# A change to a kernel

A Trainium2 kernel in raw Bass. Each change is traced through the code before it is run; then its result is given, and at the end why.

## The inputs

From the reference program:

~~~python
kernel_name = 'mk_xattn_ffn_d2_seqx_r8_4cc5ed'
~~~

The reference program's inputs, by name, type and shape:

~~~text
x: float32 [32, 128, 128]
ctx_1024: float32 [32, 128, 128]
mask_BxSxS2_ik1: int32 [32, 128, 128]
L0_xattn_Wq: float32 [128, 128]
L0_xattn_Wk: float32 [128, 128]
L0_xattn_Wv: float32 [128, 128]
L0_xattn_Wo: float32 [128, 128]
L0_ffn_W1: float32 [512, 128]
L0_ffn_b1: float32 [512]
L0_ffn_W2: float32 [128, 512]
L0_ffn_b2: float32 [128]
L1_xattn_Wq: float32 [128, 128]
L1_xattn_bq: float32 [128]
L1_xattn_Wk: float32 [32, 128]
L1_xattn_bk: float32 [32]
L1_xattn_Wv: float32 [32, 128]
L1_xattn_bv: float32 [32]
L1_xattn_Wo: float32 [128, 128]
L1_xattn_bo: float32 [128]
L1_xattn_ln_g: float32 [128]
L1_xattn_ln_b: float32 [128]
L1_ffn_wg_red: float32 [16, 128]
L1_ffn_wg: float32 [8, 16]
L1_ffn_w1: float32 [8, 128, 512]
L1_ffn_b1: float32 [8, 512]
L1_ffn_w2: float32 [8, 512, 128]
L1_ffn_b2: float32 [8, 128]
~~~

## The kernel

This version passes the check below. Parts that the changes do not touch are left out, as marked.

~~~python
from contextlib import ExitStack
from functools import partial
import numpy as np
import concourse.bass as bass
from concourse import mybir
ALU = mybir.AluOpType
ACT = mybir.ActivationFunctionType
AX = mybir.AxisListType
F32 = mybir.dt.float32
BF16 = mybir.dt.bfloat16
F16 = mybir.dt.float16
I32 = mybir.dt.int32
B, S, D = 32, 128, 128
HEADS, DK = 16, 8
# ... lines 15 to 20 left out
PAIR = 2 * S
PAIRS = B // 2
BODY = 6
AHEAD = 8
START = -4
EARLY = 8
NB = (B - AHEAD) // BODY
QSLOT = (0, 0, 1, 0, 1, 2)
KSLOT = (0, 1, 0, 2, 1, 0)
SLOTS = len(QSLOT)
FIRST_SLOTS, LAST_SLOTS = (0, 2), (1, 4, 3, 5)
ONES = float(np.uint32(0x3F803F80).view(np.float32))
STRIDE = 8
MAXROW = SLOTS
TILE = 64
# ... lines 36 to 42 stand in the diff
RW = 2 * D + 4
SCORE_AT, TOKEN_AT = 2 * D, 2 * D + 1
TOKENS = B * S
BLOCKS = B + EXPERTS - 1
# ... lines 47 to 52 left out
def build(nc, a, out):
    ctx = ExitStack()
    with ctx:
        def sb(name, shape, dt=F32):
            return ctx.enter_context(nc.sbuf_tensor(name, shape, dt))
        sems = {}
        def sem(name):
            if name not in sems:
                sems[name] = ctx.enter_context(nc.semaphore(name))
            return sems[name]
        def count(value):
            return max(value, 0) if isinstance(value, int) else value
        SCORE = ctx.enter_context(nc.psum_tensor("score", [128, 2, 512], F32))
        SCORET = ctx.enter_context(nc.psum_tensor("scoreT", [128, 2, 512], F32))
        bank = [SCORE[:, 0, :], SCORE[:, 1, :], SCORET[:, 0, :], SCORET[:, 1, :]]
        bank += [ctx.enter_context(nc.psum_tensor(f"bank{i}", [128, 512], F32)) for i in range(4, 8)]
        PVOUT = bank[4]
        MAXT = bank[7][:, 264:328].bitcast(BF16)
        XNT, VAL = bank[5][:, 0:PAIR], bank[5][:, PAIR:2 * PAIR]
        HEADED = bank[4][:, PAIR:PAIR + HEADS * HALF]
        QK = bank[6]
# ... lines 74 to 77 left out
        XR = sb("XR", [128, B, RW])
        X = XR[:, :, D:2 * D]
        LX = XR[:, :, D - EXPERTS:2 * D]
        LOGITS = XR[:, :, D - EXPERTS:D]
        eye = sb("eye", [128, 128])
        eyeb = sb("eyeb", [128, 128], BF16)
# ... lines 84 to 87 left out
        cosT = sb("cosT", [128, 128])
        sinT = sb("sinT", [128, 128])
        W0 = sb("W0", [128, 6, 128])
# ... lines 91 to 116 left out
        xmv = sb("xmv", [128, B, 2])
        xrs = sb("xrs", [128, B])
        powers = sb("powers", [128, 9])
        xn = sb("xn", [128, 2, 128])
# ... lines 121 to 123 left out
        rotA = [sb(f"rotA{i}", [128, PAIR]) for i in range(2)]
        rotB = [sb(f"rotB{i}", [128, PAIR]) for i in range(2)]
        full = [sb(f"full{i}", [128, PAIR]) for i in range(2)]
        rest = [sb(f"rest{i}", [128, PAIR]) for i in range(2)]
        pieces = [sb(f"pieces{i}", [128, 2 * 3, PAIR], BF16) for i in range(3)]
        stack = [sb(f"stack{i}", [128, HEADS // 2, 2, PAIR], BF16) for i in range(3)]
        Qs = [s[:, :, 0, :] for s in stack]
        Ks = [s[:, :, 1, :] for s in stack]
        Vc = sb("Vc", [128, BODY, HEADS * VCOL])
# ... lines 133 to 179 left out
        blank = sb("blank", [128, EXPERTS, RW])
        zero = blank[:, 0, 0:2 * D]
        nothing = blank[:, 0, 0:PAIR // 2].bitcast(BF16)
# ... lines 183 to 185 left out
        base = sb("base", [1, BLOCKS], I32)
        ends = sb("ends", [1, EXPERTS], I32)
        expert = sb("expert", [1, BLOCKS], I32)
        before = sb("before", [128, 128], F16)
        onesh = sb("onesh", [128, 128], F16)
        rows_d = nc.dram_tensor("expert_rows", [(EXPERTS + 1) * REGION, RW], F32, kind="Internal").ap()
# ... lines 192 to 200 stand in the diff
            (W1Q[:], a["W1Q"]), (W1K[:], a["W1K"]), (W1V[:], a["W1V"]),
            (W1X[:, EXPERTS:], a["W1O"]), (W1OT[:], a["W1OT"]), (cols[:, 0:5], a["cols"]),
            (rowsb[:, 0, 0:32], a["bv"].partition_broadcast(128)),
            (rowsb[:, 1, :], a["bo"].partition_broadcast(128)),
            (rowsb[:, 2, :], a["b2"].partition_broadcast(128)),
# ... lines 206 to 211 stand in the diff
            (ME[:, :, FF + FC:], a["M2b"].partition_broadcast(128)),
# ... lines 213 to 219 stand in the diff
        def p_slot(L, k, half):
            return (2 * (L * B + k % BODY) + half) % SLOTS_OF_P
        def both_pieces(b, s):
            q, k = QSLOT[s], 3 + KSLOT[s]
            return pieces[b][:, q:k + 1:k - q, :]
        body = {}
        def run(step, t):
            body["i"] = t // BODY
            step(t, t % BODY)
        def run_early(step, p):
            if isinstance(p, int) and p >= PAIRS - EARLY:
                run(step, p - (PAIRS - EARLY) - AHEAD)
        def body_loop(eng, step, first=-AHEAD, before=None, end=B + 3, nb=NB):
            for t in range(first, BODY):
                if before and t in before:
                    before[t]()
                run(step, t)
            with eng.Fori(1, nb) as i:
                body["i"] = i
                for j in range(BODY):
                    step(i * BODY + j, j)
            for t in range(nb * BODY, end):
                if before and t in before:
                    before[t]()
                run(step, t)
        def body_steps(step, first, end, before=None):
            for t in range(first, end):
                if before and t in before:
                    before[t]()
                run(step, t)
# ... lines 250 to 252 left out
        def pair_loop(eng, step):
            for p in range(2):
                step(p, p)
            with eng.Fori(1, (PAIRS - EARLY) // 2) as i:
                for b in range(2):
# ... lines 258 to 263 stand in the diff
            return not isinstance(p, int) or 0 <= p < PAIRS
        def pair(k):
# ... lines 266 to 270 left out
        def every_block(step, first, end):
            for j in range(first, end):
                step(j, j % TURNS, j // TURNS + 1)
        block = ctx.enter_context(nc.Block())
# ... lines 275 to 282 stand in the diff
            def attention(L):
                T0, P0 = L * B, L * PAIRS
                n_kv = (HEADS, KV1)[L]
                def known(value):
                    return value if isinstance(value, int) else sp.snap(value)
                def load_ctx(k):
                    p, b = pair(k), turn(k)
                    if is_pair(p):
                        read, column = known(p + P0 - 2), known(p * PAIR)
                        sp.wait_ge(sem("v_projected"), count(read))
                        sp.dma_start(ctxT[b][:], ctxd[:, bass.ds(column, PAIR)]).then_inc(sem(f"ctx_loaded{L}{b}"), 16)
# ... lines 294 to 299 left out
                def stack_free(p):
                    read = 4 * P0 if L and isinstance(p, int) and p < 3 else known(4 * (p + P0 - 2))
                    sp.wait_ge(sem("scoresT_ready"), count(read))
                def blank_max(k):
                    p, b = pair(k), turn(k)
                    if is_pair(p):
                        stack_free(p)
                        sp.dma_start(rows_of(Qs[b], MAXROW), nothing).then_inc(sem(f"stacked{L}{b}"), 16)
                def stack_first(k):
                    p, b = pair(k), turn(k)
                    if is_pair(p):
# ... lines 311 to 318 stand in the diff
                    if is_pair(p):
# ... lines 320 to 328 stand in the diff
                    if is_pair(p):
                        slots = slice(k % BODY, k % BODY + 2)
                        sp.wait_ge(sem("mask_made"), known(p + 1))
                        for lo, hi in ((0, TILE), (TILE, 0)):
                            sp.dma_start(swapped[lo:lo + TILE, slots, :], mask[hi:hi + TILE, slots, :]
                                         ).then_inc(sem(f"mask_swapped{b}"), 16)
                def max_rows(t, k):
                    if is_batch(t):
                        sp.wait_ge(sem("negmaxT_ready"), t + T0 + 1)
                        sp.dma_start(rows_of(Qs[turn(k)], MAXROW)[:, :, k % 2 * S:(k % 2 + 1) * S],
                                     negpT[k % 2][:]).then_inc(sem(f"max_rows{L}{k % 2}"), 16)
                def step(t, j):
# ... lines 341 to 350 left out
                    if L and j % 2 == 0:
# ... lines 352 to 368 stand in the diff
            sp.dma_start(rows_d[0:DUMMIES * 128, 0:2 * D].rearrange("(n p) w -> p n w", p=128),
                         zero.unsqueeze(1).broadcast_to([128, DUMMIES, 2 * D])).then_inc(sem("rows_blank"), 16)
            sp.dma_start(rows_d[0:DUMMIES * 128, 2 * D:RW], a["tails"][0:DUMMIES * 128]).then_inc(sem("rows_blank"), 16)
            sp.dma_start(blank[:, :, 2 * D:RW], a["tails"][DUMMIES * 128:].rearrange("(e p) w -> p e w", p=128)
                         ).then_inc(sem("tails_loaded"), 16)
            body_loop(sp, attention(1))
            sp.wait_ge(sem("tails_loaded"), 16)
            sp.wait_ge(sem("ends_ready"), 1)
            for e in range(EXPERTS // 2):
                row = sp.value_load(ends[0:1, e:e + 1], min_val=0, max_val=(EXPERTS + 1) * REGION - 128)
                sp.dma_start(rows_d[bass.ds(row, 128), :], blank[:, e, :]).then_inc(sem("rows_blank"), 16)
# ... lines 380 to 400 left out
        def _(pe):
            pe.wait_ge(sem("first_loaded"), FIRST_LOADED)
            def quantize_sums():
                pe.wait_ge(sem("weights_loaded"), LOADED)
                pe.wait_ge(sem("abs_summed"), 2)
                nc.tensor.matmul(SUMS, ones[:], qred[:], start=True, stop=True).then_inc(sem("abs_total"), 1)
            def attention(L, folds={}):
# ... lines 408 to 416 left out
                        pe.wait_ge(sem("xn_ready"), 2 * (p + P0) + 2)
# ... lines 418 to 431 left out
                                pe.wait_ge(sem("k_rotated"), count(2 * p))
                            else:
                                pe.wait_ge(sem("k_full"), p + P0)
# ... lines 435 to 442 left out
                        pe.wait_ge(sem("k_full"), p + P0)
# ... lines 444 to 448 left out
                def project_k(k, half):
                    p, b = pair(k), turn(k)
                    if is_pair(p) and half <= 1 - L:
                        if half == 0:
                            pe.wait_ge(sem(f"ctx_loaded{L}{b}"), 16 * turns(k))
                            if L == 0 and isinstance(p, int) and p == 0:
                                pass
                            elif L == 0:
                                pe.wait_ge(sem("q_rotated"), 2 * p + 2)
                            else:
                                pe.wait_ge(sem("q_full"), p + P0 + 1)
                                pe.wait_ge(sem("base_read"), p + 1)
                        at = SCORE[:, 0, :] if L == 0 and isinstance(p, int) and p == 0 else QK
                        mm = nc.tensor.matmul(at[:, half * PAIR:(half + 1) * PAIR], W0[:, 3, :] if half else WK, ctxT[b][:],
                                              start=True, stop=True)
                        if half == 1 - L:
                            mm.then_inc(sem("k_projected"), 1)
# ... lines 466 to 486 left out
                def masks_of_scoresT(k):
                    for c in range(2):
                        for r in range(2):
                            at = r ^ c
# ... lines 491 to 542 left out
                def pv(t, half, k):
# ... lines 544 to 550 left out
                    for r in range(2):
                        c = half * 2 + r
                        for i in range(HQ):
                            at = (packed_head(c, i) if L == 0 else c) * VCOL - r * HALF
# ... lines 555 to 584 left out
                        pe.wait_ge(sem("k_full"), pair(k + 5) + P0 + 1)
# ... lines 586 to 609 left out
                def step(t, j):
# ... lines 611 to 615 left out
                    out_transpose(t - 2)
                    if j % 2 == 0:
# ... lines 618 to 630 stand in the diff
                        project_q(j + 7, 0)
                        project_q(j + 7, 1)
# ... lines 633 to 715 left out
            def gate_turn():
                pe.wait_ge(sem("gate_unit"), 5)
                nc.tensor.transpose(FOLD[0:GATE, 0:EXPERTS], wgs[:, 1, :], eye[0:EXPERTS, 0:EXPERTS]).then_inc(sem("gate_T"), 1)
# ... lines 719 to 733 left out
                nc.tensor.matmul(FOLD, ones[:], W1G[:], start=True, stop=True).then_inc(sem("ln_summed"), 1)
            step = attention(0, {B - 8: quantize_sums, B - 6: gate_turn, B - 5: gate_through, B - 4: gate_sums,
# ... lines 736 to 741 stand in the diff
                first_transposes()
                first_up()
            body_loop(pe, step, START, {B + 1: first_products})
            rest()
            body_loop(pe, early, EARLY - AHEAD, {B + 4: counts}, LAST)
            experts()
        @block.scalar
        def _(act):
            act.wait_ge(sem("ones_set"), 1)
            nc.scalar.activation(warm[:], ones[:, 0:1], ACT.Exp).then_inc(sem("warm"), 1)
            def attention(L):
                T0, P0 = L * B, L * PAIRS
                def evac_xnT(k):
                    p = pair(k)
                    if is_pair(p):
                        act.wait_ge(sem("xn_transposed"), p + P0 + 1)
                        act.wait_ge(sem("q_projected"), count(p + P0))
                        nc.scalar.copy(xnT[:], XNT).then_inc(sem("xnT_ready"), 1)
                def whole(k, which):
                    p = pair(k)
                    if is_pair(p):
                        nm = "qk"[which]
                        act.wait_ge(sem(f"{nm}_projected"), p + P0 + 1)
                        act.wait_ge(sem(f"{nm}_pieces"), count(3 * (p + P0)))
                        nc.scalar.activation(full[which][:], QK[:, 0:PAIR], ACT.Identity, bias=cols[:, which:which + 1]
                                             ).then_inc(sem(f"{nm}_full"), 1)
                def high(k, which):
                    p = pair(k)
                    if is_pair(p):
                        nm = "qk"[which]
                        act.wait_ge(sem(f"{nm}_full"), p + P0 + 1)
                        act.wait_ge(sem(f"stacked{L}{turn(k)}"), count(16 * (SLOTS + 1) * (turns(k) - 1)))
                        nc.scalar.copy(pieces[turn(k)][:, 3 * which, :], full[which][:]).then_inc(sem(f"{nm}_high"), 1)
                def values(k):
                    p = pair(k)
                    if is_pair(p):
                        n_kv = (HEADS, KV1)[L]
                        src = VAL.rearrange("p (b n) -> p b n", b=2)[:, :, 0:n_kv * DK]
# ... lines 780 to 784 left out
                def exps(t, half, k):
                    if is_batch(t):
                        act.wait_ge(sem("scoresT_ready"), 2 * (t + T0) + half + 1)
                        act.wait_ge(sem("pv_done"), count(2 * (t + T0) + half - 2))
                        at = 2 * p_slot(L, k, half)
# ... lines 790 to 807 left out
                def normalise(k, tiles):
                    p = pair(k)
                    if is_pair(p):
                        if L == 0:
                            group = next(g for g, (_, end) in enumerate(GROUPS) if 2 * p < end) if isinstance(p, int) else len(GROUPS) - 1
                            act.wait_ge(sem("shifted0"), 2 * group + 2)
                        else:
                            act.wait_ge(sem("shifted1"), p + 1)
                        act.wait_ge(sem("xn_transposed"), count(p + P0))
                        for i in tiles:
                            x = X[:, 2 * p + i, :] if isinstance(p, int) else X[:, bass.ds(p * 2 + i, 1), :].rearrange("p o d -> p (o d)")
                            at = slice(2 * p + i, 2 * p + i + 1) if isinstance(p, int) else bass.ds(p * 2 + i, 1)
                            nc.scalar.activation(xn[:, i, :], x, ACT.Identity, bias=xsh[:, at], scale=xrs[:, at]
                                                 ).then_inc(sem("xn_ready"), 1)
                def normalise_out(k):
                    u, b = pair(k), turn(k)
                    if is_pair(u):
                        act.wait_ge(sem("m_shifted"), u + 1)
                        act.wait_ge(sem("logits_centred"), u + 1)
                        for i in range(2):
                            at = slice(2 * u + i, 2 * u + i + 1) if isinstance(u, int) else bass.ds(u * 2 + i, 1)
                            nc.scalar.activation(ex[:, b, i, :], lg[:, b, i, :], ACT.Exp, scale=mrstd[:, at]).then_inc(sem("gate_exp"), 1)
                        for i in range(2):
                            if isinstance(u, int):
                                y, x, at = XR[:, 2 * u + i, 0:D], X[:, 2 * u + i, :], slice(2 * u + i, 2 * u + i + 1)
                            else:
                                at = bass.ds(u * 2 + i, 1)
                                y = XR[:, at, 0:D].rearrange("p o d -> p (o d)")
                                x = X[:, at, :].rearrange("p o d -> p (o d)")
# ... lines 837 to 843 stand in the diff
                        if j % 2 == 0:
# ... lines 845 to 852 left out
                        evac_xnT(j + 7)
# ... lines 854 to 866 stand in the diff
                        normalise(j + 9, (0, 1))
                return step
            def ffn(early):
                def evac_xnT(p, b):
                    if is_pair(p):
                        act.wait_ge(sem("f_transposed"), p + 1)
                        act.wait_ge(sem("f_up"), count(2 * (p - 1)))
                        nc.scalar.copy(fxnT[:, b, :], bank[b][:, 0:PAIR]).then_inc(sem("f_xnT_ready"), 1)
# ... lines 875 to 885 left out
                def first_evacs():
                    act.wait_ge(sem("weights_loaded"), LOADED)
# ... lines 888 to 893 left out
            def experts():
                def step(j, r, turn):
                    n1, n2 = (r + 1) % TURNS, (r + 2) % TURNS
                    if j + 2 < BLOCKS:
                        act.wait_ge(sem("b_transposed"), count(j + 3))
                        nc.scalar.copy(bxT[n2], bank[0][:, 0:128]).then_inc(sem("b_xT_ready"), 1)
# ... lines 900 to 904 left out
                        ins.then_inc(sem("b_gelu"), 1)
# ... lines 906 to 916 stand in the diff
            rest()
            body_loop(act, early, EARLY - AHEAD, None, LAST, nb=NB - 1)
            act.wait_ge(sem("tails_loaded"), 16)
            act.wait_ge(sem("ends_ready"), 1)
            for e in range(EXPERTS // 2, EXPERTS):
                row = act.value_load(ends[0:1, e:e + 1], min_val=0, max_val=(EXPERTS + 1) * REGION - 128)
                nc.scalar.dma_start(rows_d[bass.ds(row, 128), :], blank[:, e, :]).then_inc(sem("rows_blank"), 16)
            experts()
        @block.gpsimd
        def _(pool):
            nc.gpsimd.memset(powers[:, 0:4], -0.5).then_inc(sem("powers_set"), 1)
            nc.gpsimd.memset(powers[:, 4:5], 0.5).then_inc(sem("powers_set"), 1)
            nc.gpsimd.memset(powers[:, 5:9], LN_EPS).then_inc(sem("powers_set"), 1)
# ... lines 930 to 938 stand in the diff
                nc.gpsimd.tensor_tensor(rs_, mv_[:, :, 1:2].rearrange("p n o -> p (n o)"), powers[:, 5:5 + n], ALU.add).then_inc(sem(name + "_rstd"), 1)
                pool.wait_ge(sem(name + "_rstd"), 2 * index + 1)
                nc.gpsimd.tensor_tensor(rs_, rs_, powers[:, 0:n], ALU.pow).then_inc(sem(name + "_rstd"), 1)
            def x_shift(name, tiles, n, index):
                nc.gpsimd.tensor_tensor(xsd[:, tiles], xmv[:, tiles, 1], powers[:, 5:6].broadcast_to([128, n]), ALU.add
                                        ).then_inc(sem(name + "_rstd"), 1)
                pool.wait_ge(sem(name + "_rstd"), 3 * index + 1)
                nc.gpsimd.tensor_tensor(xrs[:, tiles], xsd[:, tiles], powers[:, 0:1].broadcast_to([128, n]), ALU.pow
                                        ).then_inc(sem(name + "_rstd"), 1)
                pool.wait_ge(sem(name + "_rstd"), 3 * index + 2)
                nc.gpsimd.tensor_tensor(xsh[:, tiles], xmv[:, tiles, 0], xrs[:, tiles], ALU.mult).then_inc(sem(name + "_rstd"), 1)
                pool.wait_ge(sem(name + "_rstd"), 3 * index + 3)
                nc.gpsimd.tensor_tensor(xsh[:, tiles], zero[:, 0:n], xsh[:, tiles], ALU.subtract).then_inc(sem(name), 2)
            def x_deviation(tiles, index):
                pool.wait_ge(sem("shifted1_rstd"), 3 * index + 2)
                nc.gpsimd.tensor_tensor(xsd[:, tiles], xsd[:, tiles], xrs[:, tiles], ALU.mult).then_inc(sem("x_deviated"), 2)
            def x_group(g):
                lo, end = GROUPS[g]
                pool.wait_ge(sem("x0_stats"), 2 * end)
                x_shift("shifted0", slice(lo, end), end - lo, g)
            def attention(L):
# ... lines 960 to 962 left out
                def whole(k, which):
                    p = pair(k)
                    if is_pair(p) and not by_vector(p, which):
                        nm = "qk"[which]
                        pool.wait_ge(sem(f"{nm}_rotated"), 2 * p + 2)
                        pool.wait_ge(sem(f"{nm}_pieces"), count(3 * (p + P0)))
                        nc.gpsimd.tensor_tensor(full[which][:], rotA[which][:], rotB[which][:], ALU.add).then_inc(sem(f"{nm}_full"), 1)
                def cut(k, which):
                    p = pair(k)
                    if is_pair(p) and not by_vector(p, which):
                        nm = "qk"[which]
# ... lines 974 to 980 left out
                def split_max(t, k):
                    if is_batch(t):
                        nm = negmax[:, k % 2]
# ... lines 984 to 1002 left out
                        pool.wait_ge(sem("xn_ready"), 2 * (p + P0) + 2)
# ... lines 1004 to 1007 left out
                def mean_rstd(u):
                    if is_pair(u):
# ... lines 1010 to 1012 left out
                        nc.gpsimd.tensor_tensor(rs, mmv[:, tiles, 1], powers[:, 5:7], ALU.add).then_inc(sem("m_rstd"), 1)
# ... lines 1014 to 1017 left out
                def scatter(t):
                    if is_batch(t):
# ... lines 1020 to 1022 left out
                        nc.gpsimd.indirect_dma_start(out=rows_d, out_offset=bass.IndirectOffsetOnAxis(ap=sloti[:, t:t + 1], axis=0),
                                                     in_=XR[:, t, :], in_offset=None).then_inc(sem("scattered"), 16)
                def step(t, j):
                    split_max(t + 1, j + 1)
                    k, which = (j + 4, 1) if j % 2 == 0 else (j + 5, 0)
                    if L and j % 2 == 1:
                        out_rstd((t - 3) // 2)
                    cut(k, which)
                    if L == 0:
                        if j % 2 == 0:
# ... lines 1033 to 1039 stand in the diff
                            scatter(24)
                            scatter(25)
# ... lines 1042 to 1044 left out
                            mean_rstd((t - 5) // 2)
                        for i in scattered_at(t):
# ... lines 1047 to 1055 stand in the diff
            early = attention(1)
            def ffn_rstd(p, b):
                if is_pair(p):
                    rstd_of("f_xn_ready", p, 2, fmv[:, b], frstd[:, b], 2)
            def ffn_bias(p):
                if is_pair(p):
                    pool.wait_ge(sem("f_xn_ready"), 2 * p + 2)
                    x = X[:, 2 * p:2 * p + 2, :] if isinstance(p, int) else X[:, bass.ds(p * 2, 2), :]
                    nc.gpsimd.tensor_tensor(x, x, rowsb[:, 2:3, :].broadcast_to([128, 2, 128]), ALU.add).then_inc(sem("f_biased"), 1)
# ... lines 1065 to 1079 left out
            pool.wait_ge(sem("weights_loaded"), LOADED)
# ... lines 1081 to 1084 left out
            pool.wait_ge(sem("tokens_numbered"), 1)
            body_steps(early, EARLY - AHEAD, LAST)
            def step(j, r, turn):
                pool.wait_ge(sem("b_y_ready"), count(j + 1))
                pool.sem_inc(sem("going_out"), 1)
                at_ = by[r].bitcast(I32)[:, D:D + 1]
# ... lines 1091 to 1096 left out
        def _(dve):
            nc.vector.memset(ones[:], 1.0).then_inc(sem("ones_set"), 1)
            nc.vector.memset(XR[:, :, SCORE_AT:RW], 0.0).then_inc(sem("tails_cleared"), 1)
# ... lines 1100 to 1111 stand in the diff
                dve.wait_ge(sem(name + "_stats"), index * 2 * n + n)
                dve.sem_inc(sem("stats_seen"), 1)
                for i in range(n):
                    nc.vector.bn_aggr(mv_[:, i, :], st_[:, i, :]).then_inc(sem(name + "_stats"), 1)
            def norm_apply(name, index, n, src, mv_, rs_, dst):
                dve.wait_ge(sem(name + "_rstd"), count(2 * (index + 1)))
                for i in range(n):
                    nc.vector.tensor_scalar(dst(i), src(i), mv_[:, i, 0:1], rs_[:, i:i + 1], ALU.subtract, ALU.mult
                                            ).then_inc(sem(name), 1)
            def attention(L, folds={}):
                T0, P0 = L * B, L * PAIRS
                n_kv = (HEADS, KV1)[L]
                NORM = (2, 4)[L]
                def x_of(p):
                    if isinstance(p, int):
                        return lambda i: X[:, 2 * p + i, :]
                    return lambda i: X[:, bass.ds(p * 2 + i, 1), :].rearrange("p o d -> p (o d)")
                def rotate(k, which):
                    p = pair(k)
                    if not is_pair(p):
# ... lines 1132 to 1152 stand in the diff
                    dve.wait_ge(sem("k_pieces"), 2)
                    nc.vector.tensor_tensor(pieces[0][:, 5, :], r, pieces[0][:, 4, :], ALU.subtract).then_inc(sem("k_pieces"), 1)
                def values(k):
                    p, j = pair(k), k % BODY
                    if is_pair(p):
                        m = n_kv * DK
                        dve.wait_ge(sem("v_projected"), p + P0 + 1)
                        dve.wait_ge(sem("pv_done"), count(4 * (p + P0) - 8))
                        v = Vc[:, j:j + 2, 0:n_kv * VCOL].rearrange("p b (h e) -> p b h e", e=VCOL)[:, :, :, 0:DK]
                        bias = rowsb[:, 0, 0:m].rearrange("p (h d) -> p h d", d=DK).unsqueeze(1).broadcast_to([128, 2, n_kv, DK])
                        src = VAL.rearrange("p (b n) -> p b n", b=2)[:, :, 0:m].rearrange("p b (h d) -> p b h d", d=DK)
                        nc.vector.tensor_tensor(v, src, bias, ALU.add).then_inc(sem("v_ready"), 1)
# ... lines 1165 to 1174 left out
                def maxima(t, half, k):
                    if is_batch(t):
                        dve.wait_ge(sem("scores_ready"), 2 * (t + T0) + half + 1)
                        dve.wait_ge(sem("negmax_split"), count(4 * (t + T0) - 4))
                        nc.vector.tensor_reduce(negmax[:, k % 2, :, half * HQ:(half + 1) * HQ],
                                                SCORE[:].rearrange("p r (h k) -> p r h k", h=HQ),
                                                AX.X, ALU.max, negate=True).then_inc(sem("maxima"), 1)
# ... lines 1182 to 1212 left out
                                dve.wait_ge(sem("k_full"), pair(k + 8) + P0 + 1)
# ... lines 1214 to 1251 left out
                def carry(u):
# ... lines 1253 to 1256 left out
                    nc.vector.tensor_tensor(both[:], chosen[:, r, 0, :], chosen[:, r, 1, :], ALU.add).then_inc(sem("summed"), 1)
                    dve.wait_ge(sem("summed"), 2 * u + 1)
                    nc.vector.tensor_tensor(sums[:, (u + 1) % TURNS, :], sums[:, r, :], both[:], ALU.add).then_inc(sem("summed"), 1)
# ... lines 1260 to 1265 left out
                def place_of(u):
                    if is_pair(u):
                        dve.wait_ge(sem("ranked"), u + 1)
                        nc.vector.tensor_tensor(product[:], RANKS.rearrange("p (t e) -> p t e", e=EXPERTS), chosen[:, u % TURNS],
                                                ALU.mult).then_inc(sem("ranks_read"), 1)
                        dve.wait_ge(sem("ranks_read"), u + 1)
                        with nc.allow_low_precision("row numbers are exact"):
                            nc.vector.tensor_reduce(sloti[:, 2 * u:2 * u + 2], product[:], AX.X, ALU.add).then_inc(sem("slots_ready"), 1)
                def score(u):
                    if is_pair(u):
                        tiles = slice(2 * u, 2 * u + 2)
                        dve.wait_ge(sem("gate_exp"), 2 * u + 2)
                        nc.vector.tensor_reduce(top[:, 2, tiles], ex[:, u % TURNS], AX.X, ALU.add).then_inc(sem("gate_summed"), 1)
# ... lines 1279 to 1286 stand in the diff
                    else:
                        rotate(j + 5, 1)
# ... lines 1289 to 1291 left out
                    if isinstance(t, int) and t in folds:
# ... lines 1293 to 1321 left out
            def ffn(early):
# ... lines 1323 to 1329 left out
                def normalise(p, b):
                    if is_pair(p):
                        dve.wait_ge(sem("f_transposed"), count(p - 1))
                        norm_apply("f_xn_ready", p, 2, x_of(p), fmv[:, b], frstd[:, b], lambda i: fxn[:, b, i, :])
                def add(p):
# ... lines 1335 to 1368 left out
            def table():
# ... lines 1370 to 1396 left out
                nc.vector.scalar_tensor_tensor(place[:, 2, :], blk[:], 128.0, place[:, 1, :], ALU.mult, ALU.add).then_inc(sem("placing"), 1)
                dve.wait_ge(sem("placing"), 13)
                nc.vector.tensor_scalar(base[:], place[:, 2, :], float(EXPERTS * REGION), None, ALU.add).then_inc(sem("expert_ready"), 1)
            def experts():
# ... lines 1401 to 1404 left out
                def step(j, r, turn):
# ... lines 1406 to 1408 left out
                    if 0 <= j < BLOCKS:
# ... lines 1410 to 1414 left out
                        nc.vector.scalar_tensor_tensor(XB[r][:, 0:D], b2e[r], XB[r][:, SCORE_AT - D:SCORE_AT - D + 1],
                                                       XB[r][:, 0:D], ALU.mult, ALU.add).then_inc(sem("b_biased"), 1)
                    read_expert(j + 3)
                    if 0 <= j < BLOCKS:
                        dve.wait_ge(sem("b_biased"), count(j + 1))
                        dve.wait_ge(sem("b_down"), count(j + 1))
                        nc.vector.scalar_tensor_tensor(by[r][:, 0:D], bank[4 + r][:, 0:D], XB[r][:, SCORE_AT - D:SCORE_AT - D + 1],
                                                       XB[r][:, 0:D], ALU.mult, ALU.add).then_inc(sem("b_y_ready"), 1)
                dve.wait_ge(sem("expert_ready"), 1)
                dve.wait_ge(sem("experts_loaded"), EXPERTS_LOADED)
                read_expert(0)
# ... lines 1426 to 1432 stand in the diff
                for t in range(lo, end):
                    nc.vector.bn_aggr(xmv[:, t, :], xst[:, t, :]).then_inc(sem("x0_stats"), 1)
            step = attention(0, {B - 8: lambda: mean_abs(), B - 7: lambda: gate_unit(), B - 6: lambda: gate_turned(),
                                 B - 5: lambda: gate_plain(), B - 4: lambda: gate_centred(), B - 3: lambda: scale_norm(),
# ... lines 1437 to 1447 stand in the diff
            FW = (F1[:], F2[:].rearrange("p c n -> p (c n)"))
            def sum_weights():
                dve.wait_ge(sem("weights_loaded"), LOADED)
                for i, w in enumerate(FW):
                    nc.vector.tensor_reduce(qred[:, i:i + 1], w, AX.X, ALU.add, apply_absolute_value=True).then_inc(sem("abs_summed"), 1)
            def mean_abs():
                dve.wait_ge(sem("abs_total"), 1)
                nc.vector.tensor_scalar(qgam[:], SUMS, 1.0 / (FF * D), 1e-5, ALU.mult, ALU.add).then_inc(sem("mean_abs"), 1)
                dve.wait_ge(sem("mean_abs"), 1)
                nc.vector.reciprocal(qred[:], qgam[:]).then_inc(sem("mean_abs"), 1)
            def quantize(i):
                w = FW[i]
                dve.wait_ge(sem("mean_abs"), 2)
                nc.vector.tensor_scalar(w, w, qred[:, i:i + 1], 1.0, ALU.mult, ALU.min).then_inc(sem(f"quant{i}"), 1)
                dve.wait_ge(sem(f"quant{i}"), 1)
                nc.vector.tensor_scalar(w, w, -1.0, BIG_ROUND, ALU.max, ALU.add).then_inc(sem(f"quant{i}"), 1)
                dve.wait_ge(sem(f"quant{i}"), 2)
                nc.vector.tensor_scalar(w, w, BIG_ROUND, None, ALU.subtract).then_inc(sem("quantized"), 1)
            def gate_square():
                sum_weights()
                nc.vector.tensor_tensor(wgs[:, 0, :], wgr[:], wgr[:], ALU.mult).then_inc(sem("gate_unit"), 1)
                dve.wait_ge(sem("gate_unit"), 1)
                nc.vector.tensor_reduce(wgn[:, 0:1], wgs[:, 0, :], AX.X, ALU.add).then_inc(sem("gate_unit"), 1)
# ... lines 1471 to 1517 left out
def rope_tables():
# ... lines 1519 to 1521 left out
    cosT = np.zeros((2, DK, HEADS // 2, S), np.float32)
    sinT = np.zeros((2, DK, HEADS // 2, S), np.float32)
# ... lines 1524 to 1537 left out
def kernel(**inputs):
# ... lines 1539 to 1551 left out
    cosT, sinT = rope_tables()
# ... lines 1553 to 1589 left out
~~~

## The check

Each version is built for the chip and then run in the instruction-level simulator with its race detector on. The run must end, and the outputs must be finite and agree with the reference within bounds. A version can fail by a data race, a semaphore race, a deadlock, NaN or inf, wrong values, a read of memory that it has not written, or a refusal by the build. The simulator fills memory that was never written with NaN and refuses most reads of bytes that still belong to an earlier tile.

## Change 1, to the kernel above

~~~diff
--- before.py
+++ after.py
@@ -36,7 +36,7 @@
 VW = DK + 1
 VCOL = 32
 HALF = VCOL // 2
-GROUPS = ((0, 2), (2, 8), (8, 16), (16, 20), (20, 24), (24, 28), (28, 32))
+GROUPS = ((0, 2), (2, 8), (8, 12), (12, 16), (16, 20), (20, 24), (24, 28), (28, 32))
 SCALE = float(1.0 / np.sqrt(np.float32(DK)))
 MASKED = -float(2.0 ** 100)
 LN_EPS = 1e-5
@@ -192,9 +192,9 @@
         xd = a["x"].rearrange("b s d -> s b d")
         maskd = a["mask"].rearrange("b q k -> q b k")
         ctxd = a["ctxT"]
+        w0 = a["W0"].rearrange("n e m -> e n m")
         first_loads = [
-            (eye[:], a["eye"]), (W0[:], a["W0"].rearrange("n e m -> e n m")), (cosT[:], a["cosT"]), (sinT[:], a["sinT"]),
-            (eyeb[:], a["eyeb"]),
+            (W0[:, 0:4, :], w0[:, 0:4, :]), (eye[:], a["eye"]), (cosT[:], a["cosT"]), (sinT[:], a["sinT"]),
         ]
         other_loads = [
             (wgr[:], a["wg"]), (negI[:], a["negI"]), (upper[:], a["upper"]),
@@ -206,6 +206,7 @@
             (F1b[:], a["F1b"]), (WGR[:], a["WGR"]), (rank[:], a["rank"].partition_broadcast(128)),
             (before[:], a["before"]), (blk[:], a["blk"].rearrange("(o n) -> o n", o=1)),
         ]
+        EAGER = 13
         late_loads = [(F1[:], a["F1"]), (F2[:], a["F2"].rearrange("(c p) n -> p c n", p=128))]
         expert_loads = [
             (ME[:, :, FF:FF + FC], a["M1b"]),
@@ -213,7 +214,7 @@
             (ME[:, :, 0:FF], a["M1"].rearrange("e p n -> p e n")),
             (M2[:], a["M2"].rearrange("e (c p) n -> p e c n", p=128)),
         ]
-        X_CHUNKS = 4
+        X_CHUNKS = ((0, 2), (2, 8), (8, 16), (16, 24), (24, 32))
         FIRST_LOADED, LOADED, EXPERTS_LOADED = 16 * len(first_loads), 16 * (len(other_loads) + len(late_loads)), 16 * len(expert_loads)
         def rows_of(tile, s):
             return tile[s:s + 15 * STRIDE + 1:STRIDE]
@@ -258,6 +259,8 @@
                     step(i * 2 + b, b)
             for p in range(PAIRS - EARLY, PAIRS):
                 step(p, p % 2)
+        def first_pair(L, t):
+            return L == 0 and isinstance(t, int) and t == 1 - AHEAD
         def is_batch(t):
             return not isinstance(t, int) or 0 <= t < B
         def is_pair(p):
@@ -275,8 +278,8 @@
         @block.sync
         def _(sp):
             def load_x_chunk(c):
-                w = B // X_CHUNKS
-                sp.dma_start(X[:, c * w:(c + 1) * w, :], xd[:, c * w:(c + 1) * w, :]).then_inc(sem(f"x_loaded{c}"), 16)
+                lo, end = X_CHUNKS[c]
+                sp.dma_start(X[:, lo:end, :], xd[:, lo:end, :]).then_inc(sem(f"x_loaded{c}"), 16)
             load_x_chunk(0)
             for dst, src in first_loads:
                 sp.dma_start(dst, src).then_inc(sem("first_loaded"), 16)
@@ -311,8 +314,9 @@
                         high, middle = known(p + P0 + 1), known(3 * (p + P0) + 1)
                         sp.wait_ge(sem("q_high"), high)
                         sp.wait_ge(sem("k_high"), high)
-                        sp.wait_ge(sem("q_pieces"), middle)
                         for s in FIRST_SLOTS:
+                            if QSLOT[s] == 1:
+                                sp.wait_ge(sem("q_pieces"), middle)
                             sp.dma_start(rows_of(stack[b], s), both_pieces(b, s)).then_inc(sem(f"stacked{L}{b}"), 16)
                 def stack_last(k):
                     p, b = pair(k), turn(k)
@@ -320,9 +324,10 @@
                         middle, low = known(3 * (p + P0) + 1), known(3 * (p + P0) + 3)
                         sp.wait_ge(sem("k_pieces"), middle)
                         for s in LAST_SLOTS:
-                            if s == LAST_SLOTS[2]:
+                            if KSLOT[s] == 2:
+                                sp.wait_ge(sem("k_pieces"), low)
+                            if QSLOT[s] == 2:
                                 sp.wait_ge(sem("q_pieces"), low)
-                                sp.wait_ge(sem("k_pieces"), low)
                             sp.dma_start(rows_of(stack[b], s), both_pieces(b, s)).then_inc(sem(f"stacked{L}{b}"), 16)
                 def swap_mask(k):
                     p, b = pair(k), turn(k)
@@ -352,17 +357,25 @@
                         swap_mask(j + 4)
                 return step
             step = attention(0)
-            for t in range(-AHEAD, START):
+            run(step, -AHEAD)
+            run(step, -AHEAD + 1)
+            load_x_chunk(1)
+            sp.dma_start(eyeb[:], a["eyeb"]).then_inc(sem("rest_loaded"), 16)
+            sp.dma_start(W0[:, 4:6, :], w0[:, 4:6, :]).then_inc(sem("rest_loaded"), 16)
+            for t in range(-AHEAD + 2, START):
                 run(step, t)
-            load_x_chunk(1)
-            for dst, src in other_loads:
+            load_x_chunk(2)
+            for dst, src in other_loads[:EAGER]:
                 sp.dma_start(dst, src).then_inc(sem("weights_loaded"), 16)
+            def load_others():
+                for dst, src in other_loads[EAGER:]:
+                    sp.dma_start(dst, src).then_inc(sem("weights_loaded"), 16)
             def load_late():
                 for dst, src in late_loads:
                     sp.dma_start(dst, src).then_inc(sem("weights_loaded"), 16)
             sp.wait_ge(sem("stacks_cleared"), 6)
             sp.wait_ge(sem("zeros_set"), 1)
-            body_loop(sp, step, START, {-2: partial(load_x_chunk, 2), 1: partial(load_x_chunk, 3), 3: load_late})
+            body_loop(sp, step, START, {-2: partial(load_x_chunk, 3), -1: load_others, 1: partial(load_x_chunk, 4), 3: load_late})
             for dst, src in expert_loads:
                 sp.dma_start(dst, src).then_inc(sem("experts_loaded"), 16)
             sp.wait_ge(sem("zeros_set"), 1)
@@ -618,13 +631,17 @@
                         project_v(j + 4)
                     else:
                         xn_transposes(j + 7)
+                        if first_pair(L, t):
+                            project_k(j + 7, 0)
+                            project_k(j + 7, 1)
                     scores(t + 2, 1, j + 2)
                     scoresT(t, 1, j)
                     out_project(t - 2, j - 2)
                     regroup(t - 1)
                     if j % 2 == 0:
-                        project_k(j + 6, 0)
-                        project_k(j + 6, 1)
+                        if not first_pair(L, t - 1):
+                            project_k(j + 6, 0)
+                            project_k(j + 6, 1)
                     else:
                         if L:
                             base_logits(j + 7)
@@ -736,6 +753,8 @@
                                  B - 3: gate_of_output, B - 2: bias_through, B - 1: column_sums})
             for t in range(-AHEAD, START):
                 run(step, t)
+            pe.wait_ge(sem("rest_loaded"), 32)
+            pe.wait_ge(sem("values_cleared"), 2)
             early = attention(1)
             first_transposes, first_up, rest = ffn(early)
             def first_products():
@@ -837,7 +856,8 @@
                             nc.scalar.activation(y, x, ACT.Identity, bias=mshift[:, at], scale=mrstd[:, at]).then_inc(sem("m_normal"), 1)
                 def step(t, j):
                     if j % 2 == 0:
-                        high(j + 4, 1)
+                        if not first_pair(L, t - 3):
+                            high(j + 4, 1)
                     else:
                         high(j + 5, 0)
                     if L:
@@ -854,13 +874,14 @@
                     exps(t, 1, j)
                     if L == 0 and j % 2 == 0:
                         values(j + 4)
-                    if isinstance(t, int) and t == -AHEAD:
-                        normalise(j + 8, (0, 1))
-                    elif L == 0:
+                    if L == 0:
                         if j % 2 == 0:
-                            normalise(j + 8, (1,))
+                            if not first_pair(L, t + 1):
+                                normalise(j + 8, (1,))
                         else:
                             normalise(j + 9, (0,))
+                        if first_pair(L, t - 1):
+                            high(j + 6, 1)
                     elif j % 2 == 0:
                         normalise_out(j - 6)
                     else:
@@ -906,11 +927,10 @@
                 nc.scalar.activation(warm[:], ones[:, 0:1], ACT.Gelu).then_inc(sem("warm"), 1)
                 every_block(step, -2, BLOCKS)
             step = attention(0)
+            act.wait_ge(sem("zeros_set"), 1)
+            nc.scalar.copy(Qs[2], blank[:].rearrange("p e w -> p (e w)")[:, 0:HEADS * S // 2].bitcast(BF16).rearrange("p (h s) -> p h s", s=PAIR)).then_inc(sem("stacks_cleared"), 1)
             for t in range(-AHEAD, START):
                 run(step, t)
-                if t == -AHEAD + 2:
-                    act.wait_ge(sem("zeros_set"), 1)
-                    nc.scalar.copy(Qs[2], blank[:].rearrange("p e w -> p (e w)")[:, 0:HEADS * S // 2].bitcast(BF16).rearrange("p (h s) -> p h s", s=PAIR)).then_inc(sem("stacks_cleared"), 1)
             early = attention(1)
             first_evacs, rest = ffn(early)
             body_loop(act, step, START, {B + 1: first_evacs}, nb=NB - 1)
@@ -930,9 +950,16 @@
             nc.gpsimd.memset(blank[:], 0.0).then_inc(sem("zeros_set"), 1)
             pool.wait_ge(sem("powers_set"), 3)
             pool.wait_ge(sem("zeros_set"), 1)
-            pool.wait_ge(sem("tails_cleared"), 1)
-            nc.gpsimd.iota(XR[:].bitcast(I32)[:, :, TOKEN_AT:TOKEN_AT + 1].rearrange("p t o -> p (t o)"), pattern=[[S, B]], base=0,
-                           channel_multiplier=1).then_inc(sem("tokens_numbered"), 1)
+            def number_tokens():
+                pool.wait_ge(sem("tails_cleared"), 1)
+                nc.gpsimd.iota(XR[:].bitcast(I32)[:, :, TOKEN_AT:TOKEN_AT + 1].rearrange("p t o -> p (t o)"), pattern=[[S, B]], base=0,
+                               channel_multiplier=1).then_inc(sem("tokens_numbered"), 1)
+            def clear(i):
+                nc.gpsimd.memset(stack[i][:].bitcast(F32)[:, :, 0, :], 0.0).then_inc(sem("stacks_cleared"), 1)
+            def clear_values():
+                heads = Vc[:].rearrange("p b (h e) -> p (b h) e", e=VCOL)
+                nc.gpsimd.memset(heads[:, :, DK + 1:VCOL], 0.0).then_inc(sem("values_cleared"), 1)
+                nc.gpsimd.memset(heads[:, :, DK], 1.0).then_inc(sem("values_cleared"), 1)
             def rstd_of(name, index, n, mv_, rs_, depth=1):
                 pool.wait_ge(sem(name + "_stats"), count(2 * n * (index + 1)))
                 pool.wait_ge(sem(name), count(n * (index + 1 - depth)))
@@ -1033,7 +1060,7 @@
                             whole(j + 6, 0)
                         else:
                             whole(j + 5, 1)
-                        if isinstance(t, int) and 1 <= t <= 4:
+                        if isinstance(t, int) and 1 <= t <= 5:
                             x_group(2 + t)
                     if L:
                         if t == B:
@@ -1047,9 +1074,11 @@
                             scatter(i)
                 return step
             step = attention(0)
-            for i in range(2):
-                nc.gpsimd.memset(stack[i][:].bitcast(F32)[:, :, 0, :], 0.0).then_inc(sem("stacks_cleared"), 1)
+            clear(0)
             x_group(0)
+            clear(1)
+            clear_values()
+            number_tokens()
             x_group(1)
             for t in range(-AHEAD, START):
                 run(step, t)
@@ -1100,12 +1129,8 @@
             nc.vector.memset(onesh[:], 1.0).then_inc(sem("ones_set"), 1)
             nc.vector.memset(first[:], 0.0).then_inc(sem("ones_set"), 1)
             nc.vector.memset(negp[:], 0.0).then_inc(sem("ones_set"), 1)
-            heads = Vc[:].rearrange("p b (h e) -> p (b h) e", e=VCOL)
-            nc.vector.memset(heads[:, :, DK + 1:VCOL], 0.0).then_inc(sem("ones_set"), 1)
-            nc.vector.memset(heads[:, :, DK], 1.0).then_inc(sem("ones_set"), 1)
-            dve.wait_ge(sem("ones_set"), 6)
+            dve.wait_ge(sem("ones_set"), 4)
             nc.vector.memset(first[0:1, 2, EXPERTS:EXPERTS + 1], -128.0 * B).then_inc(sem("ones_set"), 1)
-            dve.wait_ge(sem("ones_set"), 7)
             def norm_stats(name, index, n, src, st_, mv_):
                 for i in range(n):
                     nc.vector.bn_stats(st_[:, i, :], src(i)).then_inc(sem(name + "_stats"), 1)
@@ -1132,21 +1157,25 @@
                         return
                     nm = "qk"[which]
                     dve.wait_ge(sem(f"{nm}_projected"), p + P0 + 1)
+                    if L == 0 and which == 1 and isinstance(p, int) and p == 0:
+                        cut_first_k()
+                        return
                     dve.wait_ge(sem(f"{nm}_full"), count(p + P0))
-                    first_k = L == 0 and which == 1 and isinstance(p, int) and p == 0
-                    at = SCORE[:, 0, :] if first_k else QK
+                    turn_by_tables(nm, which, QK)
+                def turn_by_tables(nm, which, at):
                     for tab, dst, off in ((cosT, rotA, 0), (sinT, rotB, PAIR)):
                         ins = nc.vector.tensor_tensor(
                             dst[which][:].rearrange("p (b s) -> p b s", b=2),
                             at[:, off:off + PAIR].rearrange("p (b s) -> p b s", b=2),
                             tab[:].unsqueeze(1).broadcast_to([128, 2, 128]), ALU.mult)
                         ins.then_inc(sem(f"{nm}_rotated"), 1)
-                    if first_k:
-                        cut_first_k()
+                def turn_first_k():
+                    dve.wait_ge(sem("k_projected"), 1)
+                    turn_by_tables("k", 1, SCORE[:, 0, :])
+                    dve.wait_ge(sem("k_rotated"), 2)
+                    nc.vector.tensor_tensor(full[1][:], rotA[1][:], rotB[1][:], ALU.add).then_inc(sem("k_full"), 1)
                 def cut_first_k():
                     h, f, r = pieces[0][:, 3, :], full[1][:], rest[1][:]
-                    dve.wait_ge(sem("k_rotated"), 2)
-                    nc.vector.tensor_tensor(f, rotA[1][:], rotB[1][:], ALU.add).then_inc(sem("k_full"), 1)
                     dve.wait_ge(sem("k_high"), 1)
                     nc.vector.tensor_tensor(pieces[0][:, 4, :], f, h, ALU.subtract).then_inc(sem("k_pieces"), 1)
                     nc.vector.tensor_tensor(r, f, h, ALU.subtract).then_inc(sem("k_pieces"), 1)
@@ -1279,8 +1308,10 @@
                         dve.wait_ge(sem("gate_summed"), u + 1)
                         nc.vector.reciprocal(XR[:, tiles, SCORE_AT], top[:, 2, tiles]).then_inc(sem("scored"), 1)
                 def step0(t, j):
-                    if isinstance(t, int) and 0 <= t <= 3:
+                    if isinstance(t, int) and 0 <= t <= 4:
                         x_group(3 + t)
+                    if first_pair(L, t):
+                        turn_first_k()
                     maxima(t + 2, 0, j + 2)
                     if j % 2 == 0:
                         rotate(j + 6, 0)
@@ -1426,7 +1457,9 @@
                 every_block(step, -2, BLOCKS)
             def x_group(g):
                 lo, end = GROUPS[g]
-                dve.wait_ge(sem(f"x_loaded{lo // (B // X_CHUNKS)}"), 16)
+                for c, (a0, a1) in enumerate(X_CHUNKS):
+                    if a0 <= lo < a1:
+                        dve.wait_ge(sem(f"x_loaded{c}"), 16)
                 for t in range(lo, end):
                     nc.vector.bn_stats(xst[:, t, :], X[:, t, :]).then_inc(sem("x0_stats"), 1)
                 dve.wait_ge(sem("x0_stats"), lo + end)
@@ -1437,11 +1470,18 @@
                                  B - 2: lambda: fold_bias(), B - 1: lambda: fold_norm()})
             def clear(i):
                 nc.vector.memset(stack[i][:].bitcast(F32)[:, :, 1, :], ONES).then_inc(sem("stacks_cleared"), 1)
+            def normalise_first():
+                dve.wait_ge(sem("shifted0_rstd"), 2)
+                for i in range(2):
+                    nc.vector.tensor_scalar(xn[:, i, :], X[:, i, :], xmv[:, i, 0:1], xrs[:, i:i + 1], ALU.subtract, ALU.mult
+                                            ).then_inc(sem("xn_ready"), 1)
+            clear(0)
             x_group(0)
+            clear(1)
+            normalise_first()
+            clear(2)
+            dve.wait_ge(sem("first_loaded"), FIRST_LOADED)
             x_group(1)
-            for i in range(3):
-                clear(i)
-            dve.wait_ge(sem("first_loaded"), FIRST_LOADED)
             for t in range(-AHEAD, START):
                 run(step, t)
             dve.wait_ge(sem("zeros_set"), 1)
~~~

### Trace

1. Hunks in order.
- GROUPS: (8,16) splits into (8,12),(12,16), so there are eight groups.
- Loads: W0 loads as 0:4 first. W0[4:6] and eyeb move to a new `rest_loaded`. `EAGER = 13` splits other_loads. X_CHUNKS becomes five ranges.
- `first_pair` is true only for L=0 and t=-7.
- SP: x chunk bounds; q_pieces and k_pieces waits per slot; chunk, rest and other loads moved.
- PE: project_k of pair 0 moves from t=-6 to t=-7; waits on rest_loaded 32 and values_cleared 2.
- ACT: k-high of pair 0 moves from t=-4 to t=-6; normalise of pair 0 dropped; Qs[2] clear moved up.
- Pool: iota, stack and Vc clears reordered; x_group at t=1..5.
- DVE: Vc clears dropped; ones_set 6 and 7 become 4 and none; rotation split; x_group at t=0..4; normalise_first; clears interleaved.

2. Do the group counts agree? `dve.wait_ge(sem("x0_stats"), lo + end)`: earlier groups leave 2·lo, and n bn_stats bring lo+end. Group 2 waits 20, group 3 waits 28, group 7 waits 60. Pool waits 2·end: 4, 16, 24, 32 up to 64. DVE calls groups 3..7 at t=0..4 and Pool at t=1..5, all inside the unrolled `range(first, BODY)`. The old ranges gave 3..6 with 0 and 1 named, so group 2 is called in unprinted lines. Normalise of pair 6 on ACT starts at t=3 and needs shifted0 ≥ 8, given by Pool at t=1. Symbolic p waits 2·7+2 = 16, the total of eight groups. The counts hold.

3. Which chunk does each group wait on? lo=0→0, 2→1, 8→2, 12→2, 16→3, 20→3, 24→4, 28→4. No group crosses a chunk. Chunks 3 and 4 are issued before SP steps -2 and 1. DVE first needs group 4 (tiles 16..19) at t=1 and group 6 (tiles 24..27) at t=3.

4. Can chunk 1 deadlock? DVE blocks at `x_group(1)` before its steps, until SP passes steps -8 and -7. The step body of SP is partly left out. Printed load_ctx for pair 0 waits count(-2)=0, and stacking of pair 0 belongs to later steps, since q is not cut by then. Nothing printed makes SP wait on DVE there. Chunk 1 is issued.

5. Who writes xn for pair 0? ACT at t=-8 would run `normalise(j + 8, (1,))`, but `first_pair(L, t + 1)` sees -7 and skips it. DVE writes both tiles after `shifted0_rstd ≥ 2`. The first x_shift raises 1 with the add and 2 with the pow, so xrs is complete. Pool's pow lies behind its x0_stats ≥ 4, so xmv is complete too. xn_ready reaches 2. ACT at t=-7 writes tile 0 of pair 1 after `xn_transposed ≥ 1`, which PE raises only after waiting on xn_ready 2. The two producers of xn_ready are therefore ordered, and so is the reuse of xn. The operands are fp32 SBUF tiles with [128,1] scalars, legal on VectorE.

6. The first k by hand. PE t=-7: transposes, then project_k(0) into `SCORE[:, 0, :]`, reading W0[:,3] and WK; both halves run, and the second raises k_projected. The definition of WK is left out. At t=-6, `first_pair(L, t - 1)` skips the duplicate. DVE t=-7: turn_first_k waits k_projected 1, raises k_rotated to 2, waits for it, and raises k_full to 1. ACT t=-6: `high(j + 6, 1)` is pair 0, waits k_full 1, raises k_high to 1. At t=-4, t-3=-7 suppresses the old call. DVE t=-5: rotate(j+5, 1) waits k_projected and enters cut_first_k, which waits k_high 1. Each event occurs once.

7. Does moving k0 before q0 break an implied order? PE's project_q has `pe.wait_ge(sem("k_rotated"), count(2 * p))`. For pair 1 this would be 2, but pair 1 waits on `q_rotated` 2 instead. Formerly DVE rotated q0 (t=-6) before k0 (t=-5), so k_rotated 2 implied that QK had been read. Now k_rotated is 2 already at t=-7, while q0 sits in QK. Could PE at t=-5 overwrite QK under DVE's read? project_q(1) consumes xnT of pair 1. That is written by ACT `evac_xnT(j + 7)` at t=-5, and ACT's step begins with `high(j + 5, 0)`, pair 0, waiting `q_full ≥ 1`. q_full of pair 0 adds rotA and rotB after q_rotated 2 (printed for Pool; by_vector is unprinted). ACT is strict FIFO, so the second xnT_ready follows DVE's reads of q0. The exact wait on xnT_ready is among the omitted lines, but the matmul reads xnT. The order holds by this other path too.

8. Later turns and SCORE. Pair 2's project_q at t=-3 needs k_rotated 4, and k1 is rotated at t=-3, after q1 at t=-4. project_k(1) waits q_rotated 4. scores(0) first writes SCORE at t=-2 from the stacks, which follow k_high and hence DVE's read of bank 0. No matching bank access is left unordered.

9. ACT at t=-6 runs normalise of pair 1, tile 1, and then high of k0. Its waits come from Pool x_group(1), PE t=-7 and DVE t=-7. PE t=-7 needs xnT_ready 1 for project_q, from ACT t=-7, before that step's normalise. No cycle.

10. Per-slot stack waits. FIRST_SLOTS: slot 0 reads q0,k0 (both high waits); slot 2 reads q1,k0 (q_pieces middle). LAST_SLOTS: slot 1 reads k1; slot 4 reads q1,k1, with the q middle already waited on; slot 3 has KSLOT 2, waiting k low; slot 5 has QSLOT 2, waiting q low. Every piece is covered.

11. Early readers of the deferred loads. project_v of pair 0 runs at t=-4 (j+4), after PE's rest_loaded 32. PE reads of bf16 data start with scores at t=-2. Two DMAs share rest_loaded, but the wait is for the full 32. FIRST_LOADED is 64 for four loads.

12. Vc clearing: two Pool memsets, columns 9..31 and 8; values write columns 0..7. PE waits values_cleared 2 before t=-4. stacks_cleared is Pool 2, DVE 3, ACT 1 = 6. ACT's copy reads blank after zeros_set 1 and writes the Q half of stack 2, while DVE clears its K half.

13. ones_set now ends at 5. Printed waits are ACT's 1 and DVE's 4; an unprinted 6 or 7 would hang, but none is shown. The last write to `first` is no longer waited on. The Trainium skill warns that a DVE read right behind a DVE write can be stale, so is one close? The next DVE operations are stack clears and bn_stats, so a reader of `first` comes many instructions and several waits later. The exact reader is not printed.

14. EAGER: the total on weights_loaded is unchanged, so LOADED is still met. Thirteen go before SP t=-4, the rest before t=-1. A partial-count wait is not printed. SP's early steps serve stacks and contexts, which need none of these weights.

15. Weighing: no printed fault. The riskiest access is PE's pair-1 write of QK at t=-5, closed by ACT's `high(j + 5, 0)` wait on q_full ahead of evac_xnT. The remaining risk lies in hidden waits on ones_set, weights_loaded and the definition of WK. The forecast is a pass.

Verdict before the run: it passes the check (chance of passing: 75 in 100).

### Result

The version deadlocked.

~~~text
DeadlockException: Deadlock detected!
simulate(): machine quiescent with 14 timeline(s) still parked — deadlock:
  Core 0: PE waits for ACT, ACT waits for PE.
  The program has branches, so an instruction said to be still to come may never run.
  Core 0: PE is stuck at I-3558 (EventSemaphore, just before kernel.py:435): xn_ready (Sem155) is 32 and must be >= 34. ACT I-8589 (Activation, kernel.py:839) would add 1, but comes 3 instructions after I-8585, where ACT is stuck; 23 more instructions would add to it.
  Core 0: ACT is stuck at I-8585 (EventSemaphore, ju
~~~

## Trying a fix

The message has PE short of `xn_ready` 34 with 32 reached. PE waits `2 * (p + P0) + 2`; with P0 = 16 that is pair 0 of layer 1, and 32 is layer 0's whole total. Before the change, `t == -AHEAD` called `normalise(j + 8, (0, 1))` in both layers. The change dropped that branch to hand pair 0 of layer 0 to `normalise_first`. In layer 1, t=-8 has j=4 and now reaches `normalise_out(j - 6)`; t=-7 already normalises pair 1. Nobody writes pair 0. ACT is parked at I-8585, before an activation that would add 1; that wait's text is cut, but it is likely `xn_transposed` 17 in `evac_xnT`, which PE owes. The repair must give layer 1 its two increments at t=-8 and leave layer 0 without them. ACT's branch is the place, since its `shifted1` and `xn_transposed` waits fit. The other printed `first_pair` guards already exclude layer 1.

~~~diff
--- before.py
+++ after.py
@@ -875,5 +875,7 @@
                     if L == 0 and j % 2 == 0:
                         values(j + 4)
-                    if L == 0:
+                    if L and isinstance(t, int) and t == -AHEAD:
+                        normalise(j + 8, (0, 1))
+                    elif L == 0:
                         if j % 2 == 0:
                             if not first_pair(L, t + 1):
~~~

Layer 1's pair 0 again raises `xn_ready` to 34 from ACT's step t=-8, after `shifted1` 1 and `xn_transposed` 16, exactly as in the passing kernel. Layer 0 keeps `normalise_first`, so its total stays 32. No count, space or order is new. The remaining risk is a second fault in layer 1 or the expert phase, which the stopped run never reached; all of layer 0's normalised inputs were produced, which speaks for the reordered start. Chance of passing: 87 in 100.

The patched version passed the check.

The run confirms that pair 0 of the second attention lacked its two `xn_ready` increments; the patched version was not run on a chip. The patch cures the fault and gives up nothing of the change. It does not settle which wait held ACT: `xn_transposed` 17 was a guess. The forecast's "layer 1 or the expert phase, which the stopped run never reached" is too wide: PE already stood in layer 1's first steps.

## Why change 1 failed

The second attention does not start at t = 0. `run_early` calls `run(step, p - (PAIRS - EARLY) - AHEAD)`, and p = 8 gives 8 - 8 - 8 = -8, so the opening branch of the shared ACT step served both attentions. The lines that call `run_early` and the body of `pair` are left out; the message's 32 against 34, and the pass with the branch restored, bear this reading out. That branch, which had no test of `L`, gave pair 0 of each attention its two `xn_ready` increments before the change. The rule comes from the code: a consumer in each attention needs a producer there. On a chip (not run) the same two in-order queues would wait for each other and hang.

The trace in hindsight. Step 5 went wrong. It asked "Who writes xn for pair 0?" and answered for the first attention alone: `first_pair(L, t + 1)` and `normalise_first`. Step 1 had already set down "normalise of pair 0 dropped" without naming a layer, and step 9 traced only the L = 0 steps. The trace treated the removed branch as if it belonged to the prologue of `attention(0)`. Step 15's "no printed fault" falls with it: the fault stood in the printed ACT hunk, not in the hidden waits to which the step left the remaining risk.

The removed line `if isinstance(t, int) and t == -AHEAD:` stands before `elif L == 0:`, which shows that it covers L = 1. Setting PE's `2 * (p + P0) + 2` against the increments that both attentions give would have shown the missing pair.

The group counts of step 2, the QK order of step 7 and the slot waits of step 10 hold on recounting.

To carry over. When a branch without a layer test is removed or placed under `if L == 0:` in a step shared by two attentions, run the other layer's first steps too and count its producers against the consumer's wait.
